# A change to a kernel

A Trainium2 kernel in raw Bass. Each change is traced through the code before it is run; then its result is given, and at the end why.

## The inputs

The reference program's inputs, by name, type and shape:

~~~text
x: float32 [8, 512, 256]
ctx_1024: float32 [8, 512, 256]
L0_attn_w_qkv: float32 [256, 768]
L0_attn_w_proj: float32 [256, 256]
L0_xattn_Wq: float32 [256, 256]
L0_xattn_bq: float32 [256]
L0_xattn_Wk: float32 [256, 256]
L0_xattn_bk: float32 [256]
L0_xattn_Wv: float32 [256, 256]
L0_xattn_bv: float32 [256]
L0_xattn_Wo: float32 [256, 256]
L0_xattn_bo: float32 [256]
L0_ffn_wqkv: float32 [2, 256, 1536]
L0_ffn_q_scale: float32 [2, 64]
L0_ffn_k_scale: float32 [2, 64]
L0_ffn_wo: float32 [2, 512, 256]
L0_ffn_ln_g: float32 [2, 256]
L0_ffn_ln_b: float32 [2, 256]
L0_ffn_w1: float32 [2, 256, 1364]
L0_ffn_b1: float32 [2, 1364]
L0_ffn_w2: float32 [2, 682, 256]
L0_ffn_b2: float32 [2, 256]
~~~

## The kernel

This version passes the check below. Parts that the changes do not touch are left out, as marked.

~~~python
from contextlib import ExitStack
import numpy as np
import concourse.bass as bass
from concourse import mybir
F32 = mybir.dt.float32
F32R = mybir.dt.float32r
BF16 = mybir.dt.bfloat16
ALU = mybir.AluOpType
ACT = mybir.ActivationFunctionType
AX = mybir.AxisListType.X
P = 128
S = 512
D = 256
NB = 8
NV = 2 * NB
# ... lines 16 to 19 left out
SELF_ORDER = (
# ... lines 21 to 34 left out
    (30, "scale", (0,), 2), (30, "res", (1,), 3), (31, "collect", (1,), 2), (31, "norm", (1,), 3),
)
CROSS_ORDER = (
    (0, "spread", (), 3), (0, "maxrows", (1,), 1), (0, "ot_out", (2,), 2), (1, "stack", (1,), 0), (1, "stats", (0,), 4), (2, "stats", (1,), 4),
    (2, "val", (0,), 0), (2, "ot", (3,), 2), (2, "ctx_lo", (0,), -1), (2, "val_out", (0,), 0), (2, "val", (1,), 0), (2, "val_out", (1,), 0),
    (2, "tr_hi", (0,), -1), (2, "tr", (0,), -1), (3, "tr", (1,), -1), (3, "heads_lo", (0, 0), -1), (3, "tr_hi", (1,), -1), (3, "ctx_lo", (1,), -1),
    (3, "tr_lo", (0,), -1), (3, "heads_out", (0, 0), -1), (3, "tr_lo", (1,), -1), (5, "out_hi", (0,), 3), (6, "bias1", (0, 0), -1),
    (6, "bias1_out", (0, 0), -1), (6, "heads_hi", (0, 0), -1), (6, "ctx_hi", (0,), -1), (6, "bias1", (0, 1), -1), (7, "bias1_out", (0, 1), -1),
    (8, "maxrows", (0,), 0), (9, "ctx_hi", (1,), -1), (10, "ot", (0,), 1), (10, "maxtr", (1,), 1), (10, "negmax", (1,), 1),
    (11, "heads_lo", (0, 1), -1), (13, "ot_out", (3,), 2), (13, "negmax_out", (1,), 1), (13, "out_hi", (1,), 3), (13, "ot_out", (0,), 1),
    (14, "heads_hi", (0, 1), -1), (14, "bias1_out", (1, 0), -1), (14, "bias1", (1, 0), -1), (14, "heads_lo", (1, 0), -1), (15, "sums", (), 2),
    (15, "heads_out", (0, 1), -1), (15, "heads_hi", (1, 0), -1), (16, "bias1", (1, 1), -1), (16, "bias1_out", (1, 1), -1),
    (16, "heads_out", (1, 0), -1), (17, "ot", (1,), 1), (18, "maxtr", (0,), 0), (18, "negmax", (0,), 0), (18, "inv", (), 2),
    (19, "collect", (0,), 2), (19, "out_lo", (0,), 3), (19, "out_lo", (1,), 3), (20, "add_bo", (), 2), (20, "negmax_out", (0,), 0),
    (21, "heads_lo", (1, 1), -1), (21, "load_ctx", (), -2), (22, "heads_hi", (1, 1), -1), (22, "collect", (1,), 2), (23, "rstd", (0,), 3),
    (23, "norm", (0,), 3), (23, "scale", (0,), 2), (24, "stack", (0,), -1), (25, "rstd", (1,), 3), (25, "norm", (1,), 3),
# ... lines 51 to 67 stand in the diff
                        at[min(slot + 11, 31)] += [("split_w", 1, 0), ("split_w", 1, 1)]
                    if vb == NB - 1 and (kind, part) == ("val", (1,)):
                        at[slot + 3].append(("load_w", 1, 2))
                        at[slot + 11].append(("split_w", 1, 2))
        if step == 2:
            at[10].append(("load_w", 1, 3))
# ... lines 74 to 79 stand in the diff
                both = [("score", b, g, k, half, i), ("amax", a, 4 * g + 2 * i + 1 - half, k)]
                out += [s for s in (both if half == 0 else both[::-1]) if 0 <= s[1] < NV]
            if half:
                n = 16 * b + 4 * g + k - 1
# ... lines 84 to 92 stand in the diff
    ("wrn", 0, -1), ("wqkt", 0, -1), ("wadd", 1, -1), ("wpt", 3, 1), ("wv", None, -1), ("wptc", 2, 1), ("wexp", 1, 0), ("wrecip", 0, 0),
    ("wqn", 0, -1), ("wmax", 2, 0), ("wqkl", 0, -1), ("wscore", 2, 0), ("wscale", 2, 1), ("wqkh", 0, -1), ("wscale", 3, 1), ("wscore", 3, 0),
    ("wrn", 1, -1), ("wmax", 3, 0), ("wqkl", 1, -1), ("wsum", 0, -2), ("wqkt", 1, -1), ("wptc", 3, 1), ("wsq", 0, -2), ("wqn", 1, -1), ("wpv", 0, 1),
    ("wqkh", 1, -1), ("wrot", 0, -2), ("wscale", 0, 0), ("wexp", 2, 0), ("chore_lo", None, 1), ("wrecip", 1, 0), ("wpv", 1, 1), ("wpt", 0, 0),
    ("wexp", 3, 0), ("wptc", 0, 0), ("wpt", 1, 0), ("chore", None, 0), ("woh", None, 1), ("wadd", 0, -2), ("wol", None, 1), ("wscale", 1, 0),
    ("wptc", 1, 0), ("wmax", 0, -1),
)
def window_stages(L, chores):
    out = [("wpad", L)]
    held = []
    first, last = min(k for _, _, k in WINDOW_ORDER), max(k for _, _, k in WINDOW_ORDER)
    for n in range(first, NU + last):
        if n == NU - 1:
# ... lines 106 to 113 stand in the diff
            elif kind == "chore":
                if chores:
                    held.append(chores.pop(0))
                    out += held[-1][0]
            elif kind == "chore_lo":
                if held:
                    out += held.pop(0)[1]
            elif 0 <= u < NU:
                out.append((kind, L, u) if part is None else (kind, L, u, part))
    for c in held:
        out += c[1]
    for c in chores:
        out += c[0] + c[1]
    return out + [("barrier",)]
def mlp_first(L):
    return [("mzero", L), ("mshift", L, 0), ("mshift", L, 1)]
def window_first(L):
    return [("wzero", L)] + [(kind, L, 0, half) for half in range(2) for kind in ("wtr", "wtrh", "wtrl")]
def mlp_stages(L, chores):
    out = [("mtr", L, 0, 0), ("mtr", L, 0, 1)]
    for b in range(NB + 1):
        if b == NB and L == 0:
            out += window_first(1)
        for c in range(6):
            if b < NB:
                out.append(("mup", L, b, c))
                if c == 3:
                    out.append(("mres", L, b))
            if b + 1 < NB and c == 0:
                out.append(("mstat", L, b + 1))
            if b + 1 < NB and c == 1:
                out.append(("mnorm", L, b + 1))
                if b + 2 < NB:
                    out.append(("mshift", L, b + 2))
            if b + 1 < NB and c in (2, 3):
                out.append(("mtr", L, b + 1, c - 2))
            if b >= 1 and c in (1, 2, 3, 4):
                out.append(("mdown", L, b - 1, c - 1))
            if chores and c % 2 and b >= 1:
# ... lines 153 to 162 stand in the diff
    out += mlp_stages(1, [])
    return out
def bank_turns(stages):
    turns, n, fills = {}, [0] * 8, [0] * 8
    ring = [0, 0]
    def use(key, bank, counted=1):
        n[bank] += 1
        fills[bank] += counted
# ... lines 171 to 177 stand in the diff
            use(s, ring[1] % 3)
            ring[1] += 1
        elif kind == "wtr":
            use(s, 2)
        elif kind == "wqk":
            use(s, a[2])
        elif kind == "wqkt":
            use(s, 2 - a[2])
        elif kind == "wval":
            use(s, 0)
        elif kind == "wscore":
            use(s, 4 + a[2] % 2)
        elif kind == "wpt":
            use(s, 6 + a[2] % 2)
        elif kind == "wpv" and a[2] == 1:
            use(("wo", a[0], a[1]), 3, 0)
# ... lines 194 to 215 left out
TURNS = bank_turns(STAGES)
SEMS = (
    [f"filled{k}" for k in range(8)] + [f"drained{k}" for k in range(8)] +
    ["ident", "minus_half", "ones_v", "ones", "ones_k", "zero3", "tab", "bq", "bvo", "barrier"] +
# ... lines 220 to 224 left out
    [f"qkv_in{k}" for k in range(5)] + [f"mlp_in{k}" for k in range(14)] + ["qkv_hi", "qkv_lo", "mlp_hi", "mlp_lo"] +
# ... lines 226 to 229 left out
def build(nc, t):
    with ExitStack() as ctx:
        sem = {n: ctx.enter_context(nc.semaphore("s_" + n)) for n in SEMS}
        PS = ctx.enter_context(nc.psum_tensor("PS", [P, 8, 512], F32))
        X = ctx.enter_context(nc.sbuf_tensor("X", [P, NB, 4, D], F32))
        ident = ctx.enter_context(nc.sbuf_tensor("ident", [P, P], F32))
        mhalf = ctx.enter_context(nc.sbuf_tensor("mhalf", [P, 16], F32))
        def aliases(*tensors):
            with ExitStack() as c:
                return [c.enter_context(nc.sbuf_tensor(*a)) for a in tensors]
        WQ0, WOF0 = aliases(("WQ0", [P, 2, 2, 1536], F32), ("WOF0", [P, 4, 2, D], F32))
# ... lines 241 to 284 stand in the diff
            kT = sb("kT", [P, 4, 2, S], F32R)
            V = sb("V", [P, 4, S], F32)
            SQ = sb("SQ", [P, 2, S], F32)
            RA = sb("RA", [P, 2, S], F32)
            RB = sb("RB", [P, 2, S], F32)
# ... lines 290 to 296 left out
        sb = lambda n, s, d: ctx.enter_context(nc.sbuf_tensor(n, s, d))
        HT = sb("HT", [P, 2, 2, 2, S], F32R)
        TT = sb("TT", [P, S], F32)
# ... lines 300 to 304 left out
        def filled(*stage):
            bank, _, n = TURNS[stage]
            return sem[f"filled{bank}"], n
        def drained(*stage):
            bank, n, _ = TURNS[stage]
            return sem[f"drained{bank}"], n
        def vacant(e, *stage):
            bank, n, _ = TURNS[stage]
# ... lines 313 to 329 left out
        def heads_written(e, vb, qk, tile):
            i = n_split(vb, qk, tile) - 1
            e.wait_ge(sem[f"heads{i % 3}"], 16 * (i // 3 + 1))
        barriers = {}
        def barrier(e):
            k = barriers[e] = barriers.get(e, 0) + 1
            e.drain().then_inc(sem["barrier"], 1)
            e.wait_ge(sem["barrier"], 5 * k)
# ... lines 338 to 345 left out
        def qkv_source(k):
            if k < 6:
                c, kc = divmod(k, 2)
                n = slice(512 * c, 512 * c + 512)
                return WQ[:, kc, 0, n], WQ[:, kc, 1, n], WQ0[:, kc, 1, n], lambda L: t["f_wqkv"][L, kc * P:(kc + 1) * P, n]
            kc = k - 6
            return WOF[:, kc, 0], WOF[:, kc, 1], WOF0[:, kc, 1], lambda L: t["f_wo"][L, kc * P:(kc + 1) * P, :]
# ... lines 353 to 359 left out
        def tensor(pe):
            def tr(vb, half):
# ... lines 362 to 365 left out
                else:
                    pe.wait_ge(sem["normed"], 2 * (vb - NB) + 2)
# ... lines 368 to 370 left out
                m.then_inc(fills("tr", vb, half), 1)
# ... lines 372 to 378 left out
            def rope(vb, qk, tile):
                pe.wait_ge(*drained("tr", vb, 0))
                pe.wait_ge(*drained("tr", vb, 1))
                weights_ready(0, qk)
                bank = vacant(pe, "rope", vb, qk, tile)
                project(vb, qk, tile, qk, bank).then_inc(fills("rope", vb, qk, tile), 1)
            def bias1(vb, qk, tile):
                if qk:
                    pe.wait_ge(sem["ctx_lo"], 2 * (vb - NB) + 2)
                else:
                    pe.wait_ge(*drained("tr", vb, 0))
                    pe.wait_ge(*drained("tr", vb, 1))
                weights_ready(1, qk)
                bank = vacant(pe, "bias1", vb, qk, tile)
                project(vb, qk, tile, qk, bank).then_inc(fills("bias1", vb, qk, tile), 1)
            def val(vb, half):
# ... lines 395 to 401 left out
                m.then_inc(fills("val", vb, half), 1)
            def fold():
# ... lines 404 to 409 left out
                m.then_inc(fills("fold"), 1)
            def amax(vb, h, qt):
# ... lines 412 to 414 left out
                pe.matmul(PS[:, bank, :], QS[rows, s, h // 2, qt * P:(qt + 1) * P], KS[rows, s, h // 2, :],
                          start=True, stop=True).then_inc(fills("amax", vb, h, qt), 1)
            def maxtr(vb, half):
# ... lines 418 to 421 left out
                m.then_inc(fills("maxtr", vb, half), 1)
            def score(vb, g, kt, half, i):
# ... lines 424 to 429 left out
                pe.matmul(PS[:, bank, :], KS[rows, s, pair, kt * P:(kt + 1) * P], QS[rows, s, pair, :],
                          start=True, stop=True).then_inc(fills("score", vb, g, kt, half, i), 1)
            def pv(vb, g, kt):
                if g == 0 and kt == 0:
# ... lines 434 to 436 left out
                    pe.wait_ge(*drained("val", vb, 0))
                    pe.wait_ge(*drained("val", vb, 1))
                for half in range(2):
                    for i in range(2):
                        pe.wait_ge(*drained("score", vb, g, kt, half, i))
                if kt == 0 and (vb or g):
                    pe.wait_ge(sem["ot"], 4 * vb + g)
                for hh in range(4):
                    m = pe.matmul(PS[32 * hh:32 * hh + 17, 3, :], VP[:, vb % 2, kt, 4 * g + hh, :], PT[:, kt % 2, hh, :],
                                  start=kt == 0, stop=kt == 3)
                m.then_inc(sem["pv"], 1)
            def proj(vb, half):
# ... lines 449 to 451 left out
                bank = vacant(pe, "proj", vb, half)
                for i in range(2):
                    tok = slice((2 * half + i) * P, (2 * half + i + 1) * P)
                    for kc in range(2):
                        m = terms(PS[:, bank, i * D:(i + 1) * D], (OCr[:, kc, 0, tok], OCr[:, kc, 1, tok]),
                                  (WO[:, cross, kc, 0], WO[:, cross, kc, 1]), pe, kc == 0, kc == 1)
                m.then_inc(fills("proj", vb, half), 1)
# ... lines 459 to 464 stand in the diff
                m.then_inc(fills("wtr", L, b, half), 1)
            def window_project(L, u, part, bank):
                b, i = divmod(u, 4)
                if i == 0:
# ... lines 469 to 473 left out
                for kc in range(2):
                    m = terms(PS[:, bank, :], [XT[:, b % 2, kc, k, i * P:(i + 1) * P] for k in range(2)],
                              [WQ[:, kc, k, part * S:(part + 1) * S] for k in range(2)], pe, kc == 0, kc == 1)
# ... lines 477 to 567 left out
            does = dict(tr=tr, rope=rope, bias1=bias1, val=val, fold=fold, amax=amax, maxtr=maxtr, score=score, pv=pv, proj=proj, wtr=wtr, wqk=wqk, wval=wval, wqkt=wqkt, wscore=wscore, wpt=wpt, wpv=wpv,
                        wout=wout, mtr=mtr, mup=mup, mdown=mdown, barrier=lambda: barrier(pe))
# ... lines 570 to 572 left out
        def scalar(act):
            def split_w(kind, j):
                for kc in range(2):
                    raw, hi, _ = weight_source(kind, j, kc)
                    act.wait_ge(sem[f"w_in{2 * j + kc}"], 16 * (kind + 1))
                    act.copy(hi, raw).then_inc(sem["w_hi"], 1)
            def tr_hi(vb, half):
                act.wait_ge(*filled("tr", vb, half))
                if vb and half == 0:
                    act.wait_ge(*filled("val", vb - 1, 1))
                act.copy(xT[:, half, 0], PS[:, TURNS["tr", vb, half][0], :]).then_inc(sem["x_hi"], 1)
            def ctx_hi(vb, kc):
                act.wait_ge(sem["ctx_in"], 16 * (vb - NB + 1))
                act.wait_ge(*filled("bias1", vb, 0, 1))
                act.copy(xT[:, kc, 0], tab[:, kc]).then_inc(sem["x_hi"], 1)
            def rope_out(vb, qk, tile):
                act.wait_ge(*filled("rope", vb, qk, tile))
                if vb:
                    act.wait_ge(sem["heads_lo"], n_split(vb - 1, qk, tile))
                act.activation(TM[:, qk, 2 * tile], PS[:, TURNS["rope", vb, qk, tile][0], :], ACT.Copy, scale=1.0 if qk else 0.25).then_inc(
                    drains("rope", vb, qk, tile), 1)
            def bias1_out(vb, qk, tile):
                if vb == NB:
                    act.wait_ge(sem["bq"], 16)
                act.wait_ge(*filled("bias1", vb, qk, tile))
                act.wait_ge(sem["heads_lo"], n_split(vb - 1, qk, tile))
                act.activation(TM[:, qk, tile], PS[:, TURNS["bias1", vb, qk, tile][0], :], ACT.Identity,
                               bias=bq[:, 2 * qk + tile:2 * qk + tile + 1]).then_inc(drains("bias1", vb, qk, tile), 1)
            def heads_hi(vb, qk, tile):
# ... lines 602 to 604 left out
                else:
                    act.wait_ge(*drained("bias1", vb, qk, tile))
                if n > 3:
                    act.wait_ge(sem[f"heads{(n - 1) % 3}"], 16 * ((n - 1) // 3))
                act.copy(HL[:, (n - 1) % 3, 0], TM[:, qk, tile]).then_inc(sem["heads_hi"], 1)
            def val_out(vb, half):
                if vb == 0:
                    act.wait_ge(sem["ones_v"], 1)
                if vb >= 2 and half == 0:
                    act.wait_ge(sem["pv"], 16 * (vb - 1))
                act.wait_ge(*filled("val", vb, half))
# ... lines 616 to 618 left out
                m.then_inc(drains("val", vb, half), 1)
            def negmax(vb, half):
                act.wait_ge(*filled("maxtr", vb, half))
# ... lines 622 to 625 left out
                act.activation(NM[:], PS[0:16, TURNS["maxtr", vb, half][0], :], ACT.Copy, scale=-1.0).then_inc(drains("maxtr", vb, half), 1)
            def score(vb, g, kt, half, i):
                act.wait_ge(*filled("score", vb, g, kt, half, i))
                n = 16 * vb + 4 * g + kt
                if n >= 2 and half == 0 and i == 0:
                    act.wait_ge(sem["pv"], n - 1)
                act.activation(PT[:, kt % 2, 2 * i + half], PS[:, TURNS["score", vb, g, kt, half, i][0], :], ACT.Exp).then_inc(
                    drains("score", vb, g, kt, half, i), 1)
            def ot(vb, g):
                act.wait_ge(sem["pv"], 16 * vb + 4 * g + 4)
                if vb or g >= 2:
                    act.wait_ge(sem[f"ot_out{g % 2}"], 16 * (2 * vb + g // 2))
                act.copy(OT[:, g % 2], PS[:, 3, :]).then_inc(sem["ot"], 1)
            def out_hi(vb, tile):
                act.wait_ge(sem["oc_scaled"], 2 * vb + tile + 1)
                if vb and tile == 0:
# ... lines 642 to 650 stand in the diff
                act.copy(hi, raw).then_inc(sem["mlp_hi"], 1)
            def wtrh(L, b, half):
                act.wait_ge(*filled("wtr", L, b, half))
                if b >= 2:
                    act.wait_ge(*filled("wval", L, 4 * (b - 2) + 3))
                elif L:
                    act.wait_ge(*filled("mtr", 0, NB - 1, 1))
                act.copy(XT[:, b % 2, half, 0, half:half + S], PS[:, 2, :]).then_inc(sem["xt_hi"], 1)
# ... lines 659 to 663 left out
            def wv(L, u):
# ... lines 665 to 667 left out
                act.copy(V[:, u % 4], PS[:, 0, :]).then_inc(drains("wval", L, u), 1)
# ... lines 669 to 696 left out
            def wptc(L, u, hp):
# ... lines 698 to 705 left out
                act.copy(dst, src).then_inc(drains("wpt", L, u, hp), 1)
            def woh(L, u):
# ... lines 708 to 710 left out
                act.copy(OTr[:, 0], PS[:, 3, :].rearrange("p (c t) -> p c t", t=P)).then_inc(sem["o_hi"], 1)
            def mtr(L, b, half):
# ... lines 713 to 715 left out
                act.copy(HT[:, b % 2, half, 0], TT[:]).then_inc(sem["ht_hi"], 1)
            def mup(L, b, c):
                q, n = c % 2, P if c < 5 else 64
                turn = 6 * (NB * L + b) + c
                if c < 5:
                    act.wait_ge(*filled("gate", L, b, c))
                    gate, bias, done = PS[:, 2 * q + 1, :], cols[:, L, 5 + c:6 + c], drains("gate", L, b, c)
                else:
                    act.wait_ge(*filled("mup", L, b, c))
                    gate, bias, done = PS[64:P, 2 * q, :], cols[64:P, L, 10:11], sem["gate5"]
# ... lines 726 to 733 left out
                act.copy(UR[0:n, b % 2, c, 0], U[0:n, q]).then_inc(sem["u_hi"], 1)
            does = dict(split_w=split_w, tr_hi=tr_hi, ctx_hi=ctx_hi, rope_out=rope_out, bias1_out=bias1_out, heads_hi=heads_hi, val_out=val_out,
                        negmax=negmax, score=score, ot=ot, out_hi=out_hi, split_qkv=split_qkv, split_mlp=split_mlp, wtrh=wtrh, wsq=wsq, wv=wv, wqkh=wqkh,
                        wexp=wexp, wptc=wptc, woh=woh, mtr=mtr, mup=mup, barrier=lambda: barrier(act))
# ... lines 738 to 740 left out
        def vector(dve):
            def begin():
                dve.memset(f(NM[:]), 1.0).then_inc(sem["ones"], 1)
                dve.memset(PS[:, 3, :], 0.0).then_inc(sem["zero3"], 1)
            def split_w(kind, j):
                if kind == 0:
                    for kc in range(2):
                        raw, hi, lo = weight_source(kind, j, kc)
                        dve.wait_ge(sem["w_hi"], n_weight(kind, j, kc))
                        dve.tensor_tensor(lo, raw, f(hi), ALU.subtract).then_inc(sem["w_lo"], 1)
            def tr_lo(vb, half):
                bank = TURNS["tr", vb, half][0]
                dve.wait_ge(sem["x_hi"], n_xhi(vb, half))
                dve.tensor_tensor(xT[:, half, 1], PS[:, bank, :], f(xT[:, half, 0]), ALU.subtract).then_inc(drains("tr", vb, half), 1)
            def amax(vb, h, qt):
                dve.wait_ge(*filled("amax", vb, h, qt))
                c = 4 * (h % 2) + h % 8 // 2
                dve.tensor_reduce(MX[:, vb % 2, h // 8, qt, c:c + 1], PS[:, TURNS["amax", vb, h, qt][0], :], AX, ALU.max).then_inc(
                    drains("amax", vb, h, qt), 1)
            def fold():
                dve.wait_ge(*filled("fold"))
                dve.tensor_tensor(bb[:, 1], PS[:, TURNS["fold",][0], 0:D], bb[:, 1], ALU.add).then_inc(drains("fold"), 1)
            def inv(vb):
# ... lines 764 to 767 left out
            def res(vb, half):
                b = vb % NB
                xx = X[:, b, 2 * half:2 * half + 2]
                dve.wait_ge(*filled("proj", vb, half))
                if vb >= NB:
                    dve.wait_ge(sem["x_bo"], vb - NB + 1)
                dve.tensor_tensor(xx, PS[:, TURNS["proj", vb, half][0], :].rearrange("p (t d) -> p t d", t=2), xx, ALU.add).then_inc(
                    drains("proj", vb, half), 1)
            def stats(vb, half):
                n, T = 2 * vb + half, LNT[:, half]
                dve.wait_ge(*drained("proj", vb, half))
                for i in range(2):
                    dve.bn_stats(T[:, 6 * i:6 * i + 6], X[:, vb % NB, 2 * half + i]).then_inc(sem["stats"], 1)
                for i in range(2):
                    dve.wait_ge(sem["stats"], 2 * n + i + 1)
                    m = dve.bn_aggr(T[:, 32 + 2 * i:34 + 2 * i], T[:, 6 * i:6 * i + 6])
                m.then_inc(sem["mean_var"], 1)
            def norm_last(half):
                b, T = NB - 1, LNT[:, half]
                dve.wait_ge(sem["rstd"], 2 * NV - 1 + half)
# ... lines 788 to 790 left out
                m.then_inc(sem["normed_last"], 1)
            def window_consts():
                dve.wait_ge(sem["mask_in"], 16)
                for i in range(2):
                    dve.tensor_copy(mask[:, i], mk[:]).then_inc(sem["mask"], 1)
                dve.tensor_copy(identbf[:], ident[:]).then_inc(sem["mask"], 1)
            def rotations(L):
                dve.wait_ge(sem["rot_in"], 16 * (L + 1))
                if L == 0:
                    dve.wait_ge(sem["qks_in"], 16)
                for j in range(4):
                    dve.tensor_tensor(rot[:, j], rot[:, j], qks[:, L, j:j + 1, :].broadcast_to([P, 4, 64]), ALU.mult).then_inc(sem["rot"], 1)
# ... lines 803 to 813 stand in the diff
                hi, lo = (XT[:, b % 2, half, k, half:half + S] for k in range(2))
                dve.tensor_tensor(lo, PS[:, 2, :], f(hi), ALU.subtract).then_inc(drains("wtr", L, b, half), 1)
            def wrot(L, u, part):
                i = u % 4
                ps = PS[:, part, :].rearrange("p (h d) -> p h d", d=64)
                if u == 0:
                    dve.wait_ge(sem["rot"], 4 * L + 4)
# ... lines 821 to 823 left out
                dve.tensor_tensor(RA[:, part].rearrange("p (h d) -> p h d", d=64), ps,
                                  rot[:, 2 * part, i:i + 1, :].broadcast_to([P, 8, 64]), ALU.mult)
# ... lines 826 to 838 left out
            def wqkl(L, u, part):
# ... lines 840 to 844 left out
                else:
                    hi, lo = (kT[:, :, k, (u % 4) * P:(u % 4 + 1) * P] for k in range(2))
# ... lines 847 to 867 left out
            def wres(L, u):
# ... lines 869 to 872 left out
                dve.tensor_tensor(X[:, b, i], PS[:, 2, 0:D], X[:, b, i], ALU.add).then_inc(drains("wout", L, u), 1)
# ... lines 874 to 901 left out
            def mtr(L, b, half):
                bank, n = TURNS["mtr", L, b, half][0], 2 * (NB * L + b) + half
                if n == 0:
                    dve.wait_ge(sem["cols_in"], 16)
# ... lines 906 to 922 left out
            def mdown(L, b, i):
# ... lines 924 to 927 left out
                dve.tensor_tensor(X[:, b, i], PS[:, bank, 0:D], X[:, b, i], ALU.add).then_inc(drains("mdown", L, b, i), 1)
# ... lines 929 to 943 left out
            does = dict(begin=begin, split_w=split_w, tr_lo=tr_lo, amax=amax, fold=fold, inv=inv, res=res, stats=stats, norm_last=norm_last, window_consts=window_consts, rot=rotations, split_qkv=split_qkv, wzero=wzero,
                        wtrl=wtrl, wrot=wrot, wsum=wsum, wadd=wadd, wqkl=wqkl, wmax=wmax, wrecip=wrecip, wol=wol, wres=wres, mzero=mzero, mstat=mstat,
                        mnorm=mnorm, mtr=mtr, mup=mup, mdown=mdown, barrier=lambda: barrier(dve))
# ... lines 947 to 949 left out
        def gpsimd(pool):
            def begin():
                pool.memset(mhalf[:], -0.5).then_inc(sem["minus_half"], 1)
                pool.memset(VP[:], 1.0).then_inc(sem["ones_v"], 1)
            def split_w(kind, j):
                if kind == 1:
                    for kc in range(2):
                        raw, hi, lo = weight_source(kind, j, kc)
                        pool.wait_ge(sem["w_hi"], n_weight(kind, j, kc))
                        pool.tensor_tensor(lo, raw, f(hi), ALU.subtract).then_inc(sem["w_lo"], 1)
            def mix(vb, qk, tile):
                T = TM[:, qk]
                if vb == 0 and qk == 0 and tile == 0:
                    pool.wait_ge(sem["tab"], 16)
                pool.wait_ge(*drained("rope", vb, qk, tile))
# ... lines 965 to 974 left out
            def heads_lo(vb, qk, tile):
# ... lines 976 to 978 left out
                pool.tensor_tensor(HL[:, hb, 1], TM[:, qk, tile], f(HL[:, hb, 0]), ALU.subtract).then_inc(sem["heads_lo"], 1)
            def ctx_lo(vb, kc):
                pool.wait_ge(sem["x_hi"], n_xhi(vb, 2 + kc))
                pool.tensor_tensor(xT[:, kc, 1], tab[:, kc], f(xT[:, kc, 0]), ALU.subtract).then_inc(sem["ctx_lo"], 1)
            def maxrows(vb, half):
                src = MX[:, vb % 2, half]
                hi, lo = (MB[:, half, :, k] for k in range(2))
                for h, qt in last_maxima(vb, half):
                    pool.wait_ge(*drained("amax", vb, h, qt))
                if vb:
                    pool.wait_ge(*filled("maxtr", vb - 1, half))
                pool.tensor_copy(hi, src).then_inc(sem["max_parts"], 1)
                pool.wait_ge(sem["max_parts"], 2 * (2 * vb + half) + 1)
                pool.tensor_tensor(lo, src, f(hi), ALU.subtract).then_inc(sem["max_parts"], 1)
            def scale(vb, tile):
# ... lines 994 to 997 left out
            def out_lo(vb, tile):
                pool.wait_ge(sem["oc_hi"], 2 * vb + tile + 1)
                pool.tensor_tensor(OCr[:, tile, 1], OC[:, tile], f(OCr[:, tile, 0]), ALU.subtract).then_inc(sem["oc_lo"], 1)
            def rstd(vb, half):
# ... lines 1002 to 1008 left out
                pool.tensor_tensor(T[:, 48:50], T[:, 48:50], mhalf[:, 0:2], ALU.pow).then_inc(sem["rstd"], 1)
            def norm(vb, half):
                b, T = vb % NB, LNT[:, half]
                if vb < NV - 1:
                    pool.wait_ge(sem["rstd"], 2 * vb + half + 1)
# ... lines 1014 to 1016 left out
                    m.then_inc(sem["normed"], 1)
                if vb >= NB:
                    if vb < NV - 1:
                        pool.wait_ge(sem["normed"], 2 * vb + half + 1)
                    else:
                        pool.wait_ge(sem["normed_last"], half + 1)
                    pool.dma_start(t["x2s"][b, :, 2 * half:2 * half + 2, :], X[:, b, 2 * half:2 * half + 2]).then_inc(sem[f"x2_out{b}"], 16)
            def add_bo(vb):
                if vb == NB:
                    pool.wait_ge(*drained("fold"))
                pool.wait_ge(*filled("tr", vb, 1))
# ... lines 1028 to 1030 left out
            def split_qkv(L, k):
                if L:
                    hi, lo, raw, _ = qkv_source(k)
                    pool.wait_ge(sem["qkv_hi"], 10 + k + 1)
                    pool.tensor_tensor(lo, raw, f(hi), ALU.subtract).then_inc(sem["qkv_lo"], 1)
            def split_mlp_lo(L, k):
                hi, lo, raw, _ = mlp_source(k)
                pool.wait_ge(sem["mlp_hi"], 14 * L + k + 1)
                pool.tensor_tensor(lo, raw, f(hi), ALU.subtract).then_inc(sem["mlp_lo"], 1)
# ... lines 1040 to 1043 left out
                pool.wait_ge(sem["sumsq_max"], n)
                pool.tensor_tensor(RI[:, part], RI[:, part], mhalf[:, 0:8], ALU.pow).then_inc(sem["rnorm"], 1)
            def wqn(L, u, part):
                pool.wait_ge(sem["rnorm"], nth("wrn", L, u, part))
                pool.wait_ge(sem["roped"], nth("wadd", L, u, part))
# ... lines 1049 to 1054 stand in the diff
                h = slice(2 * hp, 2 * hp + 2)
                p = PB[:, u % 2, h, k0:]
                pool.wait_ge(sem["recip"], nth("wrecip", L, u, hp // 2))
                pool.tensor_tensor(p, p, RC[:, u % 2, h].unsqueeze(2).broadcast_to([P, 2, 256 - k0]), ALU.mult).then_inc(sem["p_scaled"], 1)
            def mstat(L, b):
# ... lines 1060 to 1074 left out
            def mres(L, b):
                if L == 0 and b == 0:
                    pool.wait_ge(sem["b2_in"], 16)
# ... lines 1078 to 1100 left out
            does = dict(begin=begin, split_w=split_w, mix=mix, mix_sum=mix_sum, heads_lo=heads_lo, ctx_lo=ctx_lo, maxrows=maxrows, scale=scale,
                        out_lo=out_lo, rstd=rstd, norm=norm, add_bo=add_bo,
                        split_qkv=split_qkv, split_mlp_lo=split_mlp_lo, wpad=wpad, wrn=wrn, wqn=wqn, wscale=wscale, mstat=mstat, mtr=mtr, mup=mup, mres=mres, mdown=mdown,
                        barrier=lambda: barrier(pool))
# ... lines 1105 to 1107 left out
        def sync(sp):
            def load_x(b):
                sp.dma_start(X[:, b], t["x"][b].rearrange("(t p) d -> p t d", p=P)).then_inc(sem[f"x_in{b}"], 16)
            def begin():
                sp.dma_start(ident[:], t["c_ident"]).then_inc(sem["ident"], 16)
                load_x(0)
            def load_w(kind, j):
                if kind == 1 and j == 0:
                    sp.wait_ge(*filled("rope", NB - 1, 1, 1))
                if kind == 1 and j == 2:
                    sp.wait_ge(*filled("val", NB - 1, 1))
                for kc in range(2):
                    raw = weight_source(kind, j, kc)[0]
                    sp.dma_start(raw, t[f"{'sx'[kind]}_{'qkvo'[j]}"][kc * P:(kc + 1) * P, :]).then_inc(sem[f"w_in{2 * j + kc}"], 16)
            def loads():
                sp.dma_start(tab[:], t["c_tab"]).then_inc(sem["tab"], 16)
                sp.wait_ge(sem["ones"], 1)
                for s in range(2):
                    for r in (48, 112):
                        sp.dma_start(f(KS[r:r + 2, s]), f(NM[:])).then_inc(sem["ones_k"], 16)
                for b in range(1, NB):
                    load_x(b)
                sp.dma_start(bq[:], t["xbqk"]).then_inc(sem["bq"], 16)
                sp.dma_start(bb[:], t["xbvo"]).then_inc(sem["bvo"], 16)
            def load_ctx(vb):
# ... lines 1133 to 1137 left out
                sp.dma_start(tab[:], t["ctxT"][:, b * S:(b + 1) * S].rearrange("(k p) s -> p k s", p=P)).then_inc(sem["ctx_in"], 16)
# ... lines 1139 to 1148 left out
            def stack(vb, half):
# ... lines 1150 to 1153 left out
                if vb >= 2:
                    sp.wait_ge(*filled("score", vb - 2, 2 * half + 1, 3, 1, 1))
# ... lines 1156 to 1161 left out
            def negmax_out(vb, half):
                sp.wait_ge(*drained("maxtr", vb, half))
                if vb >= 2:
                    sp.wait_ge(*filled("score", vb - 2, 2 * half + 1, 3, 1, 1))
                for k in range(2):
                    sp.dma_start(f(QS[48 + k:P:64, vb % 2, 4 * half:4 * half + 4]), f(NM[8 * k:8 * k + 8])).then_inc(sem["negmax_in"], 16)
            def ot_out(vb, g):
                sp.wait_ge(sem["ot"], 4 * vb + g + 1)
# ... lines 1170 to 1172 left out
                sp.dma_start(t["od"][vb % 2, g * P:(g + 1) * P], OT[:, g % 2]).then_inc(sem[f"ot_out{g % 2}"], 16)
            def collect(vb, tile):
                for o in range(2):
                    sp.wait_ge(sem[f"ot_out{o}"], 16 * (2 * vb + tile + 1))
# ... lines 1177 to 1180 left out
            def sums(vb):
                for o in range(2):
                    sp.wait_ge(sem[f"ot_out{o}"], 16 * (2 * vb + 2))
# ... lines 1184 to 1187 left out
            def inv_out(vb):
# ... lines 1189 to 1192 left out
            def spread(vb):
                sp.wait_ge(sem["recip_out"], 16 * (vb + 1))
                if vb:
                    sp.wait_ge(sem["oc_scaled"], 2 * vb)
                v = t["rs"].rearrange("(h j) i -> h (j i)", j=8)
                for tile in range(2):
                    rows = v[8 * tile:8 * tile + 8].unsqueeze(1).broadcast_to([8, 16, S])
# ... lines 1200 to 1221 stand in the diff
                if b < 2:
                    sp.wait_ge(*filled("wval", L, NU - 1))
                else:
                    sp.wait_ge(sem["hn"], NB * L + b - 1)
                sp.dma_start(XS[1:P, s], X[0:P - 1, b, :, P:D]).then_inc(sem[f"xs_in{s}"], 16)
                sp.dma_start(XS[0:1, s, 1:4], X[P - 1:P, b, 0:3, P:D]).then_inc(sem[f"xs_in{s}"], 16)
            def mres(L, b):
                if L:
                    if b:
                        sp.wait_ge(sem["x_res"], NB + b)
                    sp.dma_start(Y[:], t["x2s"][b]).then_inc(sem["y_in"], 16)
# ... lines 1233 to 1239 stand in the diff
                    does[s[0]](*s[1:])
            sp.wait_ge(sem["out"], 16 * 2 * NB)
        block = ctx.enter_context(nc.Block())
        block.tensor(tensor)
        block.scalar(scalar)
# ... lines 1245 to 1247 left out
def constants():
    n = np.arange(S, dtype=np.float32)
    inv = (1.0 / np.power(np.float32(10000.0), np.arange(0, 16, 2, dtype=np.float32) / np.float32(16))).astype(np.float32)
    fr = n[:, None] * inv[None, :]
    sin, cos = np.sin(fr), np.cos(fr)
    tab = np.zeros((P, 2, S), np.float32)
    for r in range(P):
        tab[r, 0], tab[r, 1] = cos[:, r % 8], sin[:, r % 8]
    hi = np.arange(0, 64, 2, dtype=np.float32)
    inv = (np.float32(1.0) / np.power(np.float32(10000.0), hi / np.float32(64))).astype(np.float32)
    fr = n[:, None] * inv[None, :]
    base = (hi + np.float32(0.4 * 64)) / np.float32(1.4 * 64)
    scale = np.power(base[None, :], ((n - 256) / np.float32(64))[:, None]).astype(np.float32)
    cos, sin = np.cos(fr), np.sin(fr)
    rot = np.stack([np.concatenate(v, 1) for v in (
        (cos * scale * 8, cos * scale * 8), (-sin * scale * 8, sin * scale * 8),
        (cos / scale, cos / scale), (-sin / scale, sin / scale))]).astype(np.float32)
    rot = np.ascontiguousarray(rot.reshape(4, 4, P, 64).transpose(2, 0, 1, 3))
# ... lines 1266 to 1268 left out
def layout(inputs, NB=8):
# ... lines 1270 to 1299 left out
    cols = np.concatenate([hidden(i["L0_ffn_b1"]).reshape(2, 11, P), np.zeros((2, 1, P), np.float32), i["L0_ffn_ln_g"].reshape(2, 2, P), i["L0_ffn_ln_b"].reshape(2, 2, P)], 1)
# ... lines 1301 to 1318 left out
~~~

## The check

Each version is built for the chip and then run in the instruction-level simulator with its race detector on. The run must end, and the outputs must be finite and agree with the reference within bounds. A version can fail by a data race, a semaphore race, a deadlock, NaN or inf, wrong values, a read of memory that it has not written, or a refusal by the build. The simulator fills memory that was never written with NaN and refuses most reads of bytes that still belong to an earlier tile. The race detector takes semaphore waits and drains, with what follows from them, as order. Queue order serves between TensorE's matmuls and transposes, except in the row-tile case below; on another engine it does not order a compute instruction's write after an earlier compute instruction's read, whatever the distance. It also counts as data races, when nothing orders them, two engines on one PSUM bank and 32-partition quadrant, reads included; two matmuls from different row tiles of one tiling mode into one bank and quadrant; and two Pool instructions in which different Q7 cores both read or both write the same 16 partitions, the cores being counted from each operand's start partition. A wait on an engine's compute instruction covers its earlier compute instructions. Most reads of SBUF or PSUM bytes last written under another tensor's name are refused, padding included.

## Change 1, to the kernel above

~~~diff
--- before.py
+++ after.py
@@ -51,17 +51,40 @@
     (25, "heads_out", (1, 1), -1), (26, "proj", (0,), 3), (26, "res", (0,), 3), (26, "ot", (2,), 1), (27, "inv_out", (), 2), (28, "res", (1,), 3),
     (28, "proj", (1,), 3), (31, "scale", (1,), 2), (31, "ot_out", (1,), 1),
 )
+LAST_STEP = (
+    (0, "spread", (NV - 3,)), (0, "ot_out", (NV - 2, 2)), (0, "load_consts", ()), (0, "load_qkv", (0,)),
+    (2, "ot", (NV - 2, 3)), (3, "ot_out", (NV - 2, 3)), (3, "collect", (NV - 2, 0)), (3, "sums", (NV - 2,)), (3, "collect", (NV - 2, 1)),
+    (4, "out_hi", (NV - 3, 0)), (5, "out_lo", (NV - 3, 0)), (5, "out_hi", (NV - 3, 1)), (6, "out_lo", (NV - 3, 1)),
+    (6, "inv", (NV - 2,)), (7, "inv_out", (NV - 2,)), (8, "spread", (NV - 2,)),
+    (9, "proj", (NV - 3, 0)), (9, "res", (NV - 3, 0)), (9, "stats", (NV - 3, 0)), (9, "rstd", (NV - 3, 0)), (9, "norm", (NV - 3, 0)),
+    (10, "window_consts", ()), (10, "rot", (0,)), (11, "add_bo", (NV - 2,)),
+    (12, "proj", (NV - 3, 1)), (12, "res", (NV - 3, 1)), (12, "stats", (NV - 3, 1)), (12, "rstd", (NV - 3, 1)), (12, "norm", (NV - 3, 1)),
+    (13, "scale", (NV - 2, 0)), (13, "out_hi", (NV - 2, 0)), (13, "scale", (NV - 2, 1)), (14, "out_hi", (NV - 2, 1)),
+    (14, "out_lo", (NV - 2, 0)), (15, "out_lo", (NV - 2, 1)), (16, "add_bo", (NV - 1,)),
+    (18, "proj", (NV - 2, 0)), (18, "res", (NV - 2, 0)), (18, "stats", (NV - 2, 0)), (19, "rstd", (NV - 2, 0)), (20, "norm", (NV - 2, 0)),
+    (21, "proj", (NV - 2, 1)), (21, "res", (NV - 2, 1)), (21, "stats", (NV - 2, 1)), (22, "rstd", (NV - 2, 1)), (22, "norm", (NV - 2, 1)),
+) + tuple((13 + k if k < 4 else 19 + k, "split_qkv", (0, k)) for k in range(10)) + (
+    (31, "ot_out", (NV - 1, 2)), (31, "collect", (NV - 1, 0)),
+)
+LAST_BATCH = {
+    (-3, 0): (("ot", NV - 1, 3), ("ot_out", NV - 1, 3), ("sums", NV - 1), ("collect", NV - 1, 1)),
+    (-1, 0): (("inv", NV - 1), ("inv_out", NV - 1), ("spread", NV - 1)),
+    (0, 0): (("scale", NV - 1, 0), ("out_hi", NV - 1, 0), ("scale", NV - 1, 1), ("out_lo", NV - 1, 0), ("out_hi", NV - 1, 1), ("out_lo", NV - 1, 1)),
+    (0, 60): tuple((kind, NV - 1, half) for half in range(2) for kind in ("res", "stats")),
+    (1, 0): tuple((kind, NV - 1, half) for half in range(2) for kind in ("proj", "rstd")),
+    (1, 60): (("norm_last", 0), ("norm_last", 1), ("norm", NV - 1, 0), ("norm", NV - 1, 1), ("load_mlp", 0)),
+}
 def head_stages():
     out = []
     orders = [(range(0, NB), SELF_ORDER), (range(NB, NV), CROSS_ORDER)]
     lags = [k for _, order in orders for _, _, _, k in order]
-    for step in range(min(lags), NV + max(lags)):
+    for step in range(min(lags), NV + 1):
         a, b = step, step - 1
         at = [[] for _ in range(32)]
         for batches, order in orders:
             for slot, kind, part, k in order:
                 vb = step - k
-                if vb in batches:
+                if vb in batches and (step < NV or k in (0, 1) or vb == NV - 4):
                     at[slot].append((kind, vb) + part)
                     if vb == NB - 1 and (kind, part) == ("rope", (1, 1)):
                         at[min(slot + 3, 31)] += [("load_w", 1, 0), ("load_w", 1, 1)]
@@ -74,6 +97,9 @@
             at[30].append(("split_w", 1, 3))
         if step == 3:
             at[20].append(("fold",))
+        if step == NV:
+            for slot, kind, part in LAST_STEP:
+                at[slot].append((kind,) + part)
         for slot in range(32):
             g, k, half = slot // 8, slot // 2 % 4, slot % 2
             for i in range(2):
@@ -84,9 +110,7 @@
                 if 0 <= n < 16 * NV:
                     out.append(("pv", n // 16, n // 4 % 4, n % 4))
             out += at[slot]
-        if step == NV:
-            out.append(("load_qkv", 0))
-    return out + [("norm_last", 0), ("norm_last", 1)]
+    return out + [("pv", NV - 1, 3, 3)]
 WINDOW_ORDER = (
     ("wscore", 0, 0), ("wqk", 1, -1), ("wscore", 1, 0), ("wtr", None, -2), ("wtrl", None, -2), ("wsum", 1, -1), ("wrot", 1, -1), ("wres", None, 2),
     ("wmax", 1, 0), ("wval", None, -1), ("wout", None, 2), ("wtrh", None, -2), ("wpt", 2, 1), ("wqk", 0, -2), ("wsq", 1, -1), ("wexp", 0, 0),
@@ -106,8 +130,10 @@
             out += mlp_first(L)
         if n == NU + last - 1:
             out += [("mstat", L, 0), ("mnorm", L, 0)]
-        for kind, part, k in WINDOW_ORDER:
+        for place, (kind, part, k) in enumerate(WINDOW_ORDER):
             u = n - k
+            if L == 0:
+                out += LAST_BATCH.get((n, place), ())
             if kind in ("wtr", "wtrh", "wtrl"):
                 if n >= 0 and n % 4 < 2 and n // 4 + 1 < NB:
                     out.append((kind, L, n // 4 + 1, n % 4))
@@ -153,10 +179,9 @@
                 out += chores.pop(0)
     return out + [("barrier",)]
 def all_stages():
-    qkv = [("split_qkv", 0, k) for k in range(10)]
-    out = [("begin",)] + [("load_w", 0, j) for j in range(4)] + [("loads",)] + [("split_w", 0, j) for j in range(4)] + head_stages() + [("barrier",), ("window_consts",), ("rot", 0)] + window_first(0) + qkv[:6] + [("load_mlp", 0)]
-    out += window_stages(0, [(qkv[6:8], []), (qkv[8:10], [])] + [([("split_mlp", 0, k)], [("split_mlp_lo", 0, k)]) for k in range(14)])
-    out += [("rot", 1), ("load_qkv", 1)]
+    out = [("begin",)] + [("load_w", 0, j) for j in range(4)] + [("loads",)] + [("split_w", 0, j) for j in range(4)] + head_stages() + list(LAST_BATCH[-3, 0]) + window_first(0)
+    out += window_stages(0, 6 * [([], [])] + [([("split_mlp", 0, k)], [("split_mlp_lo", 0, k)]) for k in range(14)])
+    out += [("load_rot",), ("rot", 1), ("load_qkv", 1)]
     out += mlp_stages(0, [[("split_qkv", 1, k)] for k in range(10)])
     out += [("load_mlp", 1)]
     out += window_stages(1, [([("split_mlp", 1, k)], [("split_mlp_lo", 1, k)]) for k in range(14)])
@@ -171,7 +196,9 @@
         turns[key] = (bank, n[bank], fills[bank])
     for s in stages:
         kind, a = s[0], s[1:]
-        if kind in ("tr", "rope", "bias1", "val", "maxtr", "proj", "amax", "fold"):
+        if s in (("proj", NV - 1, 0), ("proj", NV - 1, 1)):
+            use(s, 3)
+        elif kind in ("tr", "rope", "bias1", "val", "maxtr", "proj", "amax", "fold"):
             use(s, 4 + ring[0] % 4)
             ring[0] += 1
         elif kind == "score":
@@ -241,44 +268,46 @@
         WQ, WOF = aliases(("WQ", [P, 2, 2, 1536], F32R), ("WOF", [P, 4, 2, D], F32R))
         with ExitStack() as c1:
             sb = lambda n, s, d: c1.enter_context(nc.sbuf_tensor(n, s, d))
-            QS = sb("QS", [P, 2, 8, S], F32R)
-            KS = sb("KS", [P, 2, 8, S], F32R)
+            TM = sb("TM", [P, 2, 4, S], F32)
             HL = sb("HL", [P, 3, 2, S], F32R)
             xT = sb("xT", [P, 2, 2, S], F32R)
+            WO0, = aliases(("WO0", [P, 2, 2, 2, D], F32))
+            WO = sb("WO", [P, 2, 2, 2, D], F32R)
             cst = sb("cst", [P, 2, S], F32)
-            VP = sb("VP", [P, 2, 4, 16, 17], F32)
-            PT = sb("PT", [P, 2, 4, S], F32)
             OT = sb("OT", [P, 2, S], F32)
             OC = sb("OC", [P, 2, S], F32)
+            OCr = sb("OCr", [P, 2, 2, S], F32R)
             RT = sb("RT", [P, 64], F32)
             RR = sb("RR", [P, 64], F32)
-            OCr = sb("OCr", [P, 2, 2, S], F32R)
-            TM = sb("TM", [P, 2, 4, S], F32)
+            LNT = sb("LNT", [P, 2, 64], F32)
+            bb = sb("bb", [P, 2, D], F32)
+            tab = sb("tab", [P, 2, S], F32)
+            W0, = aliases(("W0", [P, 2, 2, 3, D], F32))
+            W = sb("W", [P, 2, 2, 3, D], F32R)
+            bq = sb("bq", [P, 4], F32)
             MX = sb("MX", [P, 2, 2, 4, 8], F32)
             MB = sb("MB", [P, 2, 4, 2, 8], F32R)
             NM = sb("NM", [16, S], F32R)
-            W0, WO0 = aliases(("W0", [P, 2, 2, 3, D], F32), ("WO0", [P, 2, 2, 2, D], F32))
-            W = sb("W", [P, 2, 2, 3, D], F32R)
-            WO = sb("WO", [P, 2, 2, 2, D], F32R)
-            bb = sb("bb", [P, 2, D], F32)
-            LNT = sb("LNT", [P, 2, 64], F32)
-            tab = sb("tab", [P, 2, S], F32)
-            bq = sb("bq", [P, 4], F32)
+            VP = sb("VP", [P, 2, 4, 16, 17], F32)
+            PT = sb("PT", [P, 2, 4, S], F32)
+            QS = sb("QS", [P, 2, 8, S], F32R)
+            KS = sb("KS", [P, 2, 8, S], F32R)
         c2 = ctx
         sb = lambda n, s, d: c2.enter_context(nc.sbuf_tensor(n, s, d))
         sb("room", [P, 8192], F32)
         W10, W20 = aliases(("W10", [P, 2, 2, 1408], F32), ("W20", [P, 6, 2, D], F32))
         W1 = sb("W1", [P, 2, 2, 1408], F32R)
         W2 = sb("W2", [P, 6, 2, D], F32R)
+        sb("room2", [P, 256], F32)
         rot = sb("rot", [P, 4, 4, 64], F32)
         mask = sb("mask", [P, 2, 256], BF16)
         identbf = sb("identbf", [P, P], BF16)
         cols = sb("cols", [P, 2, 16], F32)
         b2 = sb("b2", [P, 2, D], F32)
+        qks = sb("qks", [P, 2, 4, 64], F32)
+        mk = sb("mk", [P, 256], F32)
         XS, HN, ST = aliases(("XS", [P, 2, 4, P], F32), ("HN", [P, 2, 4, D], F32), ("ST", [P, 2, 128], F32))
         XT = sb("XT", [P, 2, 2, 2, S + 2], F32R)
-        qks = sb("qks", [P, 2, 4, 64], F32)
-        mk = sb("mk", [P, 256], F32)
         with ExitStack() as c3:
             sb = lambda n, s, d: c3.enter_context(nc.sbuf_tensor(n, s, d))
             qT = sb("qT", [P, 2, 8, 2, P], F32R)
@@ -459,6 +488,10 @@
             def wtr(L, b, half):
                 if L:
                     pe.wait_ge(*drained("mdown", 0, b, 3))
+                elif b < NB - 1:
+                    pe.wait_ge(sem["normed"], 2 * (NB + b) + 2)
+                else:
+                    pe.wait_ge(sem["normed_last"], 2)
                 vacant(pe, "wtr", L, b, half)
                 for i in range(4):
                     m = pe.transpose(PS[:, 2, i * P:(i + 1) * P], X[:, b, i, half * P:(half + 1) * P], ident[:])
@@ -642,9 +675,10 @@
                     act.wait_ge(*filled("proj", vb - 1, 1))
                 act.copy(OCr[:, tile, 0], OC[:, tile]).then_inc(sem["oc_hi"], 1)
             def split_qkv(L, k):
-                hi, _, raw, _ = qkv_source(k)
-                act.wait_ge(sem[f"qkv_in{k // 2}"], 32 * (L + 1))
-                act.copy(hi, raw).then_inc(sem["qkv_hi"], 1)
+                if L:
+                    hi, _, raw, _ = qkv_source(k)
+                    act.wait_ge(sem[f"qkv_in{k // 2}"], 32 * (L + 1))
+                    act.copy(hi, raw).then_inc(sem["qkv_hi"], 1)
             def split_mlp(L, k):
                 hi, _, raw, _ = mlp_source(k)
                 act.wait_ge(sem[f"mlp_in{k}"], 16 * (L + 1))
@@ -803,11 +837,15 @@
             def split_qkv(L, k):
                 if L == 0:
                     hi, lo, raw, _ = qkv_source(k)
+                    dve.wait_ge(sem[f"qkv_in{k // 2}"], 32)
+                    dve.tensor_copy(hi, raw).then_inc(sem["qkv_hi"], 1)
                     dve.wait_ge(sem["qkv_hi"], k + 1)
                     dve.tensor_tensor(lo, raw, f(hi), ALU.subtract).then_inc(sem["qkv_lo"], 1)
             def wzero(L):
                 if L:
                     dve.wait_ge(*filled("mtr", 0, NB - 1, 1))
+                else:
+                    dve.wait_ge(sem["pv"], 16 * NV)
                 dve.memset(f(XT[:, :, 1, :, 0:1]), 0.0).then_inc(sem["xt_zero"], 1)
             def wtrl(L, b, half):
                 dve.wait_ge(sem["xt_hi"], nth("wtrh", L, b, half))
@@ -1049,6 +1087,8 @@
                 ra = RA[:, part].rearrange("p (h d) -> p h d", d=64)
                 pool.tensor_tensor(ra, ra, RI[:, part].unsqueeze(2).broadcast_to([P, 8, 64]), ALU.mult).then_inc(sem["qk_normed"], 1)
             def wpad(L):
+                if L == 0:
+                    pool.wait_ge(sem["pv"], 16 * NV)
                 pool.memset(f(qT[:]), 0.0).then_inc(sem["q_pad"], 1)
             def wscale(L, u, hp):
                 k0 = 0 if u % 4 else P
@@ -1200,22 +1240,27 @@
                     sp.dma_start(cst[:, tile], rows).then_inc(sem["recip_in"], 16)
             def load_qkv(L):
                 if L == 0:
-                    sp.wait_ge(*filled("score", NV - 1, 3, 3, 1, 1))
+                    for tile in range(2):
+                        heads_written(sp, NV - 1, 1, tile)
+                        heads_written(sp, NV - 1, 0, tile)
                 for k in range(10):
                     _, _, raw, src = qkv_source(k)
                     sp.dma_start(raw, src(L)).then_inc(sem[f"qkv_in{k // 2}"], 16)
             def load_mlp(L):
+                if L == 0:
+                    sp.wait_ge(sem["normed_last"], 2)
                 for k in range(14):
                     _, _, raw, src = mlp_source(k)
                     sp.dma_start(raw, src(L)).then_inc(sem[f"mlp_in{k}"], 16)
-            def window_consts():
+            def load_consts():
+                sp.wait_ge(*filled("val", NV - 1, 1))
                 sp.dma_start(mk[:], t["c_mask"]).then_inc(sem["mask_in"], 16)
                 sp.dma_start(qks[:], t["f_qks"]).then_inc(sem["qks_in"], 16)
-            def rotations(L):
+                sp.dma_start(cols[:], t["f_cols"]).then_inc(sem["cols_in"], 16)
+                sp.dma_start(b2[:], t["f_b2"]).then_inc(sem["b2_in"], 16)
+                load_rot()
+            def load_rot():
                 sp.dma_start(rot[:], t["c_rot"]).then_inc(sem["rot_in"], 16)
-                if L == 0:
-                    sp.dma_start(cols[:], t["f_cols"]).then_inc(sem["cols_in"], 16)
-                    sp.dma_start(b2[:], t["f_b2"]).then_inc(sem["b2_in"], 16)
             def mshift(L, b):
                 s = b % 2
                 sp.wait_ge(*drained("wout", L, 4 * b + 3))
@@ -1233,7 +1278,7 @@
             does = dict(begin=begin, load_w=load_w, loads=loads, load_ctx=load_ctx, heads_out=heads_out, stack=stack, negmax_out=negmax_out, ot_out=ot_out, collect=collect,
                         sums=sums, inv_out=inv_out, spread=spread,
                         load_qkv=load_qkv,
-                        load_mlp=load_mlp, window_consts=window_consts, rot=rotations, mshift=mshift, mres=mres,
+                        load_mlp=load_mlp, load_consts=load_consts, load_rot=load_rot, mshift=mshift, mres=mres,
                         barrier=lambda: barrier(sp))
             for s in STAGES:
                 if s[0] in does:
~~~

### Trace

1. The diff, hunk by hunk.
 - New tables `LAST_STEP` and `LAST_BATCH`. `head_stages` stops at step NV, filters step NV, adds `LAST_STEP`, and ends with `("pv", NV - 1, 3, 3)`; the stages `load_qkv` and `norm_last` leave its end.
 - `window_stages` enumerates `WINDOW_ORDER` and, for L == 0, inserts `LAST_BATCH.get((n, place), ())`.
 - `all_stages` drops the barrier between heads and window 0, and pads the chores with 6 empty pairs.
 - `bank_turns` puts proj(NV-1) in bank 3.
 - SBUF order changes; `room2` is added.
 - New waits in `wtr`, `wzero`, `wpad`, `load_qkv`, `load_mlp`; `load_consts` and `load_rot` replace two functions. The L=0 hi split of WQ/WOF moves from ScalarE to VectorE.

2. Does `LAST_STEP` replace all that the filter drops at step 16? Lag 2 (vb=14): ot_out 2, ot 3, ot_out 3, collect 0 and 1, sums, inv, inv_out, add_bo, scale 0 and 1 are all listed. Lag 3 (vb=13): spread, out_hi, out_lo, proj, res, rstd, norm are listed. Lag 4: stats(12) is kept by `vb == NV - 4`; stats(13) is listed. Lag 1 is kept. The last pv has n = 16·16-1 = 255; the loop's last n is 16·15+12+3-1 = 254, so the appended stage supplies it once.

3. The overlay, in bytes from the end of `mhalf`. TM 0–16384, HL to 28672, xT to 36864, WO to 45056, cst to 49152, OT to 53248, OC to 57344, OCr to 65536, RT/RR to 66048, LNT to 66560, bb to 68608, tab to 72704, W to 84992. On the new side: WQ/WOF 0–32768, W1 to 55296, W2 to 67584, room2 to 68608, rot to 72704 (exactly tab), mask, identbf, cols, b2, qks and mk to 79232 (inside W), XT to 95680.
 Does `load_qkv(0)` land on live bytes? `heads_written` for all four (qk, tile) covers the HL reads, and TM through the split into HL. xT half 0 is read by val; `load_consts` stands just before on SP and holds `sp.wait_ge(*filled("val", NV - 1, 1))`. Closed by that line. The same line protects W; tab's last readers reach it because `bias1` with qk=1 waits on `ctx_lo`.

4. XT and the c3 buffers lie over the tail of W, bq, MX, MB, NM, VP, PT, QS and KS. `wzero` and `wpad` wait on `pv` at 256. PE increments `pv`; its earlier scores follow from the NM and QS traffic through `negmax_in`. The first `wtrh` waits on `filled("wtr", ...)`, which follows pv on PE. No unordered overwrite appears here.

5. VectorE's `split_qkv`: `dve.tensor_copy(hi, raw)` waits on `qkv_in{k // 2}` at 32, both DMAs of that semaphore; the subtract waits on `qkv_hi` at k+1. Raw is WQ0 or, for `k` from 6, WOF0, written by DMA under that name, and the F32R copy is an SBUF operand of a VectorE copy. ScalarE's L=1 increments follow `load_qkv(1)`, after a barrier, so increments do not mix.

6. Bank 3: proj(15,0) is turn 1 and proj(15,1) turn 2, followed by the `wo` turns. Could proj(15,0) meet ScalarE's ot read? proj needs OCr, which follows from collect, from ot_out and from ot(15,3). The gate line of proj itself is left out, so this rests on the OCr data path. The second half calls `vacant(pe, "proj", vb, half)`; the body of `vacant` is left out, but the previous turn's drain is `res`: `.then_inc(drains("proj", vb, half), 1)`, which is drained3.

7. Where is `res(15, half)` placed? Only in `LAST_BATCH[(0, 60)]`, since step 17 and later are gone and the filter drops lag 3 with vb=15. So does place 60 come up? `place` is the index in `WINDOW_ORDER`. Counting entries by printed row: `wscore 0 … wres` 8 (places 0–7); `wmax 1 … wexp 0` 8 (8–15); `wrn 0 … wrecip 0` 8 (16–23); `wqn 0 … wscore 3` 8 (24–31); `wrn 1 … wpv 0` 9 (32–40); `wqkh 1 … wpt 0` 8 (41–48); `wexp 3 … wscale 1` 8 (49–56); `wptc 1`, `wmax 0` 2 (57–58). The total is 59, so the last place is 58.
 Could rows be hidden? The hunk at old line 84 holds nine old lines, 84 to 92: three of pv/`at`, three removed, the `WINDOW_ORDER = (` line and the first two rows. Line 93 is `("wrn", 0, -1)`; six rows reach 98, `)` is 99, and the function header through `if n == NU - 1:` fills 100 to 105. That meets the next hunk at 106. No row is missing.

8. Follow the keys. n starts at -2. (-1, 0), (0, 0) and (1, 0) are met; (-3, 0) is added by hand. `LAST_BATCH.get((0, 60), ())` and `get((1, 60), ())` are never asked for. The stages that never appear are res(15,0), res(15,1), stats(15,·), norm_last(0) and (1), norm(15,·) and `load_mlp(0)`. Each engine only runs entries of STAGES, so the build sees no missing key from this: `TURNS` has proj, and no emitted stage looks up a turn of the absent ones.

9. What waits on them?
 - `wtr(0, 7, half)` on PE: `pe.wait_ge(sem["normed_last"], 2)`. Only `norm_last` increments it, so it stays 0. wtr b=7 comes at n = 24 and 25.
 - Pool `rstd(15, 0)`, emitted at (1, 0): its gate is left out, but its input is `mean_var`, which only `stats` raises.
 - ScalarE `split_mlp(0, k)`: `act.wait_ge(sem[f"mlp_in{k}"], 16 * (L + 1))`, with `load_mlp(0)` absent. After the six empty pairs at n = -2..3, the first one stands at n = 4.
 - PE proj(15,1), or the first `wpv` on bank 3, waits for drained3, which nothing raises.
 Two of these waits are printed in full and have no producer at all, so every schedule stops.

10. Do other faults come earlier? `load_rot` for L=1 follows the window's barrier. `load_mlp`'s own wait is moot. The ordering of X between the x2s DMA and `wres` lies in left-out lines. Nothing found on the printed lines precedes the stall.

11. Weighing: the two `LAST_BATCH` keys at place 60 exceed the last place, 58. Without `res`, `norm_last` and `load_mlp(0)`, PE and ScalarE sit at semaphores that never rise, and the other engines follow. That is certain whatever the timing, while no race was established. The run is expected not to end.

Verdict before the run: it deadlocks (chance of passing: 4 in 100).

### Result

The version deadlocked.

~~~text
DeadlockException: Deadlock detected!
simulate(): machine quiescent with 38 timeline(s) still parked — deadlock:
  core 0 I-10413: parked on SemWait { wait: SyncWait { sync_type: semaphore, id: 111, ant_name: Some("s_drained3"), wait_mode: sem_ge_imm, wait_value: Some(1), wait_reg: None }, receive_overhead_ns: 29 }
  core 0 I-24572: parked on SemWait { wait: SyncWait { sync_type: semaphore, id: 102, ant_name: Some("s_filled2"), wait_mode: sem_ge_imm, wait_value: Some(347), wait_reg: None }, receive_overhead_ns: 8 }
  core 0 I-31061: parked on SemWait { wait: SyncWait { sync_type: semaphore, id: 104, ant_name: Some("s_filled4"), wait_mode: sem_ge_imm, wait_value: Some(307), wait_reg: None }, receive_overhead_ns: 7 }
~~~

## Trying a fix

Steps 7 to 9 found it: `WINDOW_ORDER` ends at place 58, so keys `(0, 60)` and `(1, 60)` never match. `s_drained3` at 1 is likely turn 2 of bank 3, `proj(15, 1)`, missing `res(15, 0)`. Place 58 also keeps `res` ahead of VectorE's `wmax` for u=1, whose score follows `proj` on PE.

~~~diff
--- before.py
+++ after.py
@@ -71,7 +71,7 @@
     (-1, 0): (("inv", NV - 1), ("inv_out", NV - 1), ("spread", NV - 1)),
     (0, 0): (("scale", NV - 1, 0), ("out_hi", NV - 1, 0), ("scale", NV - 1, 1), ("out_lo", NV - 1, 0), ("out_hi", NV - 1, 1), ("out_lo", NV - 1, 1)),
-    (0, 60): tuple((kind, NV - 1, half) for half in range(2) for kind in ("res", "stats")),
+    (0, 58): tuple((kind, NV - 1, half) for half in range(2) for kind in ("res", "stats")),
     (1, 0): tuple((kind, NV - 1, half) for half in range(2) for kind in ("proj", "rstd")),
-    (1, 60): (("norm_last", 0), ("norm_last", 1), ("norm", NV - 1, 0), ("norm", NV - 1, 1), ("load_mlp", 0)),
+    (1, 58): (("norm_last", 0), ("norm_last", 1), ("norm", NV - 1, 0), ("norm", NV - 1, 1), ("load_mlp", 0)),
 }
 def head_stages():
~~~

Both keys now match an existing place, so `res`, `stats`, `norm_last`, `norm` and `load_mlp(0)` are emitted. `res(15, 0)` drains bank 3 before VectorE reaches the `wmax` that needs PE past `proj(15, 1)`, and `rstd` precedes `norm_last`. The first `split_mlp` stands at n = 4, after the load. The remaining risk is a race or an overlay fault in the later stages, which the stall hid; left-out waits of `proj` and `wres` decide it. Chance of passing: 82 in 100.

The patched version passed the check.

The run confirms that with both keys moved to place 58 the absent stages enter the streams and the check passes; the patched version was not run on a chip. This cures the fault and keeps the overlap of the last head batch with window 0. Nothing is given up. By the code an earlier place at n = 0 could serve `res` too. The naming of `proj(15, 1)` rests on the left-out body of `vacant`, and the two key changes were not tested apart.

## Why change 1 failed

The deciding rule comes from the code: a wait needs an increment that some engine's stream still emits and that does not itself depend on the wait, and `get` with `()` as its default hides a stage whose key is never met. Before the change, `range(min(lags), NV + max(lags))` emitted `res`, `stats` and `norm`, while `norm_last` stood in the `return` of `head_stages` and `load_mlp(0)` in `all_stages`. The Trainium skill, "Debugging Trainium Hangs", names unsatisfiable semaphore waits as a cause of hangs, so a chip would hang too (not run).

The trace in hindsight. The verdict was right, and by the true cause. Step 7 decided it: its count of the entries and its last place hold, and step 8 drew the missing stages from it.

Three clauses are false. The first is in step 7: "the filter drops lag 3 with vb=15". That pair falls at step 18, beyond `range(min(lags), NV + 1)`; the range drops it, while the filter at step 16 drops vb=13. The finding stands. The second is in step 9: two waits "have no producer at all". That holds for `normed_last`, but `all_stages` still emits `("load_mlp", 1)`, which raises every `mlp_in`. It comes after the barrier that ends window 0, which ScalarE cannot reach while it waits, so the stall follows all the same. The third is in step 9 too: `drained3`, "which nothing raises". For `c` below 5, ScalarE's `mup` reads its gate from `PS[:, 2 * q + 1, :]`, which is bank 3 for odd `c`, and takes `drains("gate", L, b, c)` as its `done`. Those stages also stand behind the barrier that ends window 0, so they cannot free `proj(15, 1)`.

Step 9's `drained3` wait rested on the left-out body of `vacant`; the message supports it. Its `normed_last` and `mlp_in` waits do not appear in the three printed entries. Step 6 also rested on the left-out gate of `proj`, and step 10 left the ordering of X to unseen lines; the patched version's pass settles both for the check only.

To carry over. When a schedule change inserts stages through a dictionary keyed by a list index with a silent default, count the list and confirm that each key is reached. Then check that every semaphore wait still has an emitted producer, and that the producer does not stand behind the wait itself.
